# A change to a kernel

A Trainium2 kernel in raw Bass. Each change is traced through the code before it is run; then its result is given, and at the end why.

## The inputs

From the reference program:

~~~python
kernel_name = 'mk_adj_resnorm_d2_adj_r2_a765ba'
_drawn_inputs = setup_inputs
def setup_inputs(seed: int=0):
    np.random.seed(seed)
    _w = jnp.asarray
    def _rec_inputs():
        import jax
        import jax.numpy as jnp
        _gk = jax.random.key(seed)
        x = -0.0005207 + 1.001 * jax.random.normal(jax.random.fold_in(_gk, 1), (2048, 256), jnp.float32)
        _w = (1.0 + jnp.arange(2048, dtype=jnp.float32)) ** (-0.5)
        _w = _w / _w.mean()
        _pij = jnp.clip(0.00195312 * _w[:, None] * _w[None, :], 0.0, 1.0)
        _a = jax.random.uniform(jax.random.fold_in(_gk, 2), (2048, 2048)) < _pij
        adj = _a.astype(jnp.int32)
        return (x, adj)
    x, adj = _rec_inputs()
    def _L0_gnn_setup():
        import jax, jax.numpy as jnp
        import numpy as np
        HEAD_SIZE = 8
        QK_DIM = 256
        V_DIM = 256
        N = 2048
        ATT_DIM = QK_DIM // HEAD_SIZE
        SCALE = ATT_DIM ** (-0.5)
        NEG_FILL = jnp.float32(-9000000000000000.0)
        key = jax.random.key(seed)
        k1, k2, k3, k4 = jax.random.split(key, 4)
        x1 = jax.random.normal(k1, (N, QK_DIM), dtype=jnp.float32)
        x2 = jax.random.normal(k2, (N, QK_DIM), dtype=jnp.float32)
        v = jax.random.normal(k3, (N, V_DIM), dtype=jnp.float32)
        adj = jax.random.randint(k4, (N, N), 0, 2, dtype=jnp.int32)
        return {'x1': x1, 'x2': x2, 'v': v, 'adj': adj}
    _L0_gnn_all = _L0_gnn_setup()
    _L0_gnn_in = {k: v for k, v in _L0_gnn_all.items() if k in ('x2', 'v')}
    del _L0_gnn_all
    def _L1_gnn_setup():
        import jax, jax.numpy as jnp
        import numpy as np
        B, IN_F, OUT_F, H = (1024, 256, 256, 8)
        D = OUT_F // H
        key = jax.random.key(seed)
        ks = jax.random.split(key, 4)
        x = jax.random.normal(ks[0], (B, IN_F), dtype=jnp.float32)
        W_w = jax.random.normal(ks[1], (OUT_F, IN_F), dtype=jnp.float32) * (1.0 / np.sqrt(IN_F))
        W_b = jnp.zeros((OUT_F,), dtype=jnp.float32)
        a = jax.random.normal(ks[2], (2 * D, 1), dtype=jnp.float32) * 0.1
        adj = jax.random.randint(ks[3], (B, B), 0, 2, dtype=jnp.int32)
        return {'x': x, 'adj': adj, 'W_w': W_w, 'W_b': W_b, 'a': a}
    _L1_gnn_all = _L1_gnn_setup()
    _L1_gnn_in = {k: v for k, v in _L1_gnn_all.items() if k in ('W_w', 'W_b', 'a')}
    del _L1_gnn_all
    return {'x': x, 'adj': adj, 'L0_gnn_x2': _L0_gnn_in['x2'], 'L0_gnn_v': _L0_gnn_in['v'], 'L1_gnn_W_w': _L1_gnn_in['W_w'], 'L1_gnn_W_b': _L1_gnn_in['W_b'], 'L1_gnn_a': _L1_gnn_in['a']}
def setup_inputs(seed=0):
    import zlib
    import numpy as np
    out = dict(_drawn_inputs(seed))
    spreads = {'L1_gnn_W_b': (0.0, 0.1)}
    factors = {}
    for name, (base, spread) in spreads.items():
        noise = np.random.default_rng([zlib.crc32(name.encode()), seed]).standard_normal(out[name].shape)
        drawn = base * np.exp(spread * noise) if base else spread * noise
        out[name] = jnp.asarray(drawn.astype(out[name].dtype))
    for name, factor in factors.items():
        out[name] = (out[name] * factor).astype(out[name].dtype)
    return out
~~~

## The kernel

This version passes the check below. Parts that the changes do not touch are left out, as marked.

~~~python
from contextlib import ExitStack
import concourse.bass as bass
from concourse import mybir
F32 = mybir.dt.float32
BF16 = mybir.dt.bfloat16
I32 = mybir.dt.int32
I16 = mybir.dt.int16
ALU = mybir.AluOpType
ACT = mybir.ActivationFunctionType
AX_X = mybir.AxisListType.X
ts = bass.ts
P = 128
H = 8
# ... lines 14 to 21 left out
TOP = 8
RUN = 16
RING = (24, 44)
# ... lines 25 to 37 stand in the diff
TURN_ON = 7
# ... lines 39 to 48 left out
class Steps:
    def __init__(self, eng, sem, base=0):
        self.eng, self.sem, self.base, self.n = eng, sem, base, 0
    def did(self, ins):
        ins.then_inc(self.sem, 1)
        self.n += 1
    def wait(self, but=0):
        if self.base + self.n - but > 0:
            self.eng.wait_ge(self.sem, self.base + self.n - but)
# ... lines 58 to 74 stand in the diff
        self.order_of = [[t for g in groups for t in GROUPS[g]] for groups in self.groups]
        self.ks, self.qs = [[], []], [[], []]
        for layer, groups in enumerate(self.groups):
            q = k = 0
            for g in groups:
                self.ks[layer].append(k)
# ... lines 81 to 91 stand in the diff
                    m = 2 if c + 1 < self.C[g] and q % RING[layer] != RING[layer] - 1 else 1
                    pairs.append((c, m))
# ... lines 94 to 99 left out
        self.pieces = {}
        i = 0
# ... lines 102 to 119 stand in the diff
            self.pens_at.append((at, at + P + 2 * x))
            at += 2 * P + 3 * x
# ... lines 122 to 125 left out
    def reports_by(self, b):
        return sum(self.reports[:self.reporting(b) + 1])
    def weighed_into(self, b):
        n0 = self.batch0[1, 0]
        return b % WEIGHTED[0] if b < n0 else (b - n0) % WEIGHTED[1]
# ... lines 131 to 134 left out
    def stored(self, layer, q):
        i = [i for i, q0 in enumerate(self.qs[layer]) if q0 <= q][-1]
        return self.q0[self.groups[layer][i]] + q - self.qs[layer][i]
    def tile_of(self, layer, k):
        return self.order.index(self.order_of[layer][k])
    def turn_of_k(self, layer, k):
        return [i for i, k0 in enumerate(self.ks[layer]) if k0 <= k][-1]
# ... lines 142 to 156 stand in the diff
            return g + (q - self.q0[g]) // 4 + 1
        return g + 1 + (3 if g > BIG_GROUP else 0)
# ... lines 159 to 165 stand in the diff
    def put(self, engine, time, rank, stage, *after, lag=0.08, holds=None, frees=None):
        after = {a for a in after if a}
        rank += LATER.get(stage[:2], LATER.get(stage[0], 0.0))
        if stage[0] in self.last:
            after.add(self.last[stage[0]])
        self.last[stage[0]] = stage
        self.stages[stage] = (engine, time, rank, after, lag, holds, frees)
# ... lines 173 to 176 left out
        for stage in done:
# ... lines 178 to 186 left out
        for stage, (_, _, _, after, _, _, _) in self.stages.items():
# ... lines 188 to 195 left out
        for stage, n in missing.items():
            if n == 0:
                able[self.stages[stage][0]].append(stage)
        out, self.begins, self.ends = [], {}, {}
# ... lines 200 to 222 left out
def all_stages(plan):
    NG, NK, NQ = len(GROUPS), len(plan.order), plan.n_chunks
    o = Order()
    put = o.put
    parts_of = [4 if SEGS[t] > 4 else 2 for t in plan.order]
    where = [(layer, g, i) for layer in range(2) for g in range(NG) for i in range(len(plan.batches[layer, g]))]
# ... lines 229 to 232 left out
    def listed(q):
        g = plan.group_of_q(q)
# ... lines 235 to 242 stand in the diff
        _, g, i = where[b]
        return ("score", 0, g, i // 2 * 2)
    def last_sums(layer, k):
        return ("sums",) + [w for w in where if w[0] == layer and k in plan.ended_in(*w)][0]
    def list_stages(g):
        n, k0, rank = len(GROUPS[g]), plan.k0[g], g - AHEAD
# ... lines 249 to 269 left out
        for i in range(len(plan.pen_turns[g])):
# ... lines 271 to 277 stand in the diff
    def gather_stages(layer, turn):
        for q in range(plan.qs[layer][turn], plan.qs[layer][turn] + plan.C[plan.groups[layer][turn]]):
# ... lines 280 to 286 left out
    def edge_stages(layer, turn):
        g = plan.groups[layer][turn]
        n, rank = layer * NG + turn, 100 * layer + turn
        early = rank - (1.3 if layer else 0.3)
        b0, nb = plan.batch0[layer, turn], len(plan.batches[layer, turn])
        last = ("weigh",) + where[b0 + nb - 1]
        if layer == 0:
# ... lines 294 to 298 left out
            for i in range(0, nb, 2):
                some = plan.batches[0, g][i:i + 2]
                c = some[-1][0] + some[-1][1]
                put("DVE", 0.65 * sum(m for _, m in some) + 0.03, rank, ("score", 0, g, i), ("queries", g, i + len(some) - 1), ("gather", 0, plan.q0[g] + c - 1),
# ... lines 303 to 314 stand in the diff
        put("ACT", 0.35, early, ("exp", layer, turn), ("scan", layer, turn), ("back",) + divmod(n - 1, NG) if n else None)
        put("PE", 0.35, early, ("back", layer, turn), ("exp", layer, turn))
        for i, (c0, m) in enumerate(plan.batches[layer, turn]):
# ... lines 318 to 321 left out
            for k in firsts:
                before = layer * NK + k - 2
# ... lines 324 to 327 left out
    def tile_stages(layer, k, rank):
        end = last_sums(layer, k)
        if layer == 0:
# ... lines 331 to 333 left out
            put("DVE" if ends_layer(k) else "ACT", 0.4 if ends_layer(k) else 0.65, rank - 0.3, ("normed", k), ("shift", k))
# ... lines 335 to 341 stand in the diff
            if k == plan.k0[g] + len(GROUPS[g]) - 1:
# ... lines 343 to 369 left out
    for g in range(NG):
        put("PE", 0.035 * plan.C[g] + 0.15, g + 2, ("turn_src", g), ("spread", g), holds="pt")
        put("DVE", 0.025 * plan.C[g] + 0.1, -50, ("add_src", g), ("turn_src", g), frees="pt")
# ... lines 373 to 380 stand in the diff
    for g in range(NG):
        gather_stages(1, g)
        edge_stages(1, g)
    for k in range(NK):
# ... lines 385 to 391 stand in the diff
    same = [i for i in range(n) if bank_of(i) == bank_of(n)]
    return plan.batch0[divmod(same[-1] + 1, len(GROUPS))] if same else 0
def general_pass(nc, block, x, xT, adj, kT, v, wT, w_b, a, out, sdT_dram, needed, out_stored, seen):
    N, C = x.shape
# ... lines 396 to 400 left out
        def sb(name, shape, dt=F32):
            return ctx.enter_context(nc.sbuf_tensor(name, shape, dt))
# ... lines 403 to 415 left out
        score = sb("score", [P, N])
# ... lines 417 to 438 left out
        const_ready = sem("const_ready")
# ... lines 440 to 668 left out
def edge_pass(nc, block, x, adj, kv, w_nat, wT, w_b, a, out, table, needed, out_stored):
    seen = {}
    N, C = x.shape
# ... lines 672 to 674 left out
    CV = H * D1
# ... lines 676 to 678 left out
    plan = Plan()
    NG = len(GROUPS)
    MAXG = max(len(g) for g in GROUPS)
    MAXK = max(KEEP)
    M0 = TOP * SEGS[BIG_TILE] * 2
    with ExitStack() as ctx:
        def sb(name, shape, dt=F32):
            return ctx.enter_context(nc.sbuf_tensor(name, shape, dt))
# ... lines 687 to 691 left out
        identb = sb("e_identb", [P, P], BF16)
        row_no = sb("e_row_no", [P, P])
# ... lines 694 to 697 left out
        tile_base = sb("e_tile_base", [P, NT])
        caps = sb("e_caps", [P, NT])
# ... lines 700 to 713 left out
        xres = sb("e_xres", [P, NT, C])
        left = sb("e_left", [P, 2, 2, MAXG, C])
# ... lines 716 to 720 left out
        src_parts = sb("e_src_parts", [P, 3, NT, H])
        search = sb("e_search", [P, PLACES_AHEAD, P])
# ... lines 723 to 727 left out
        far = sb("e_far", [P, 2, 8 * P], BF16)
        sign_row = sb("e_sign_row", [P, NT, 2])
        signs = sign_row[:, :, 0]
        row_of = sb("e_row_of", [P, plan.n_chunks])
# ... lines 732 to 735 left out
        slot_hi = sb("e_slot_hi", [P, 2, MAXG * (MAXK + 3)], BF16)
        slot_lo = sb("e_slot_lo", [P, 2, MAXG * (MAXK + 3)], BF16)
# ... lines 738 to 741 left out
        end = sb("e_end", [P, NT])
        filled = sb("e_filled", [P, NT])
        half = sb("e_half", [P, NT])
        middle = sb("e_middle", [P, NT])
# ... lines 746 to 749 left out
        rank0 = sb("e_rank0", [P, M0], BF16)
        hi0 = sb("e_hi0", [P, M0], BF16)
        lo0 = sb("e_lo0", [P, M0], BF16)
# ... lines 753 to 760 left out
        match = sb("e_match", [P, 16 * MAXK])
# ... lines 762 to 768 stand in the diff
        ring_flat = ring[:].rearrange("p r c -> p (r c)")
# ... lines 770 to 772 left out
        score = sb("e_score", [P, 2, 18, H])
# ... lines 774 to 779 left out
        weighted = [weighted_0[:, i, :] for i in range(WEIGHTED[0])] + [left_flat[:, C + i * 2 * CV:C + (i + 1) * 2 * CV] for i in range(WEIGHTED[1] - WEIGHTED[0])]
# ... lines 781 to 799 left out
        pt = psum("e_pt", [P, 512])
        pq = [psum(f"e_pq{i}", [P, 512]) for i in range(2)]
        po = [psum(f"e_po{i}", [P, 512]) for i in range(2)]
# ... lines 803 to 807 left out
        def s(name):
            if name not in S:
                S[name] = sem("e_" + name)
            return S[name]
# ... lines 812 to 816 left out
        turns_before, src_turns_before = {}, {}
        u = u_src = 0
        for stage in stages:
# ... lines 820 to 824 left out
                u_src += 1
# ... lines 826 to 837 stand in the diff
            if layer == 0:
# ... lines 839 to 845 stand in the diff
        def lens(g):
# ... lines 847 to 850 left out
        def pens_at(g, i):
            at = plan.pens_at[g][i]
            return at, at + P + (2 - i) * REACH[g]
        def width(g):
# ... lines 855 to 864 stand in the diff
        def codes_of(ap):
            return ap.bitcast(I16).rearrange("p k (c e) -> p k c e", e=2)[:, :, :, 0]
        def upper(ap):
            return ap.bitcast(BF16).rearrange("p k (c e) -> p k c e", e=2)[:, :, :, 1]
# ... lines 869 to 919 left out
        def _(pool):
# ... lines 921 to 926 left out
            nc.gpsimd.affine_select(out=below[:], in_=ones[:], compare_op=ALU.is_gt, fill=0.0, base=0,
                                    pattern=[[1, P]], channel_multiplier=-1).then_inc(s("const_ready"), 1)
            nc.gpsimd.affine_select(out=ident[:], in_=ident[:], compare_op=ALU.not_equal, fill=1.0, base=0,
                                    pattern=[[-1, P]], channel_multiplier=1).then_inc(s("const_ready"), 1)
            nc.gpsimd.iota(edge_at[:], pattern=[[P, 16]], base=0, channel_multiplier=1, allow_small_or_imprecise_dtypes=True).then_inc(s("const_ready"), 1)
# ... lines 932 to 940 stand in the diff
            nc.gpsimd.memset(kth[:], 0.0).then_inc(s("const_ready"), 1)
            nc.gpsimd.memset(mean_w[:], 1.0 / N).then_inc(s("const_ready"), 1)
            own.did(nc.gpsimd.memset(flags[:], 0.0))
            nc.gpsimd.memset(a_spread[:], 0.0).then_inc(s("cleared"), 1)
            nc.gpsimd.memset(w_ext[:, :, 0:CV], 0.0).then_inc(s("cleared"), 1)
            nc.gpsimd.memset(b_row[:, 0:CV], 0.0).then_inc(s("cleared"), 1)
            pool.wait_ge(s("cleared"), 3)
            nc.gpsimd.memset(b_row[:, 0:CV].rearrange("p (h e) -> p h e", e=D1)[:, :, D:D1], 1.0).then_inc(s("cleared"), 1)
# ... lines 949 to 955 stand in the diff
                    if q >= RING[layer]:
                        pool.wait_ge(s("weighted_ready"), plan.batch_of[layer, q - RING[layer]] + 1)
# ... lines 958 to 1053 left out
        def _(act):
            own = Steps(act, s("act_step"))
            nc.scalar.preload_act_table_set("natural_log_exp_and_others")
            for stage in stages:
                if stage[0] == "sign":
# ... lines 1059 to 1061 left out
                    nc.scalar.activation(val_signs[:, k % 2, :], adj_tile[:, k % 2, :], ACT.Sign, accum_out=signs[:, k:k + 1]).then_inc(s("sgn_ready"), 1)
                elif stage[0] == "count":
                    g = stage[1]
                    n, k0, _, _ = lens(g)
# ... lines 1066 to 1072 stand in the diff
                    K = KEEP[g]
# ... lines 1074 to 1095 left out
                elif stage[0] == "copy_big":
# ... lines 1097 to 1099 left out
                    nc.scalar.copy(slot_e[:, c % 2, :], place_banks[c % 2][:, 0:2 * M0]).then_inc(s("slots_copied"), 1)
                elif stage[0] == "copy_pens":
                    g, i = stage[1:3]
                    CH = plan.C[g] * H
                    n = pens_at(g, plan.pen_turns[g][i][-1])[1] - pens_at(g, plan.pen_turns[g][i][0])[0]
                    at = pens_at(g, plan.pen_turns[g][i][0])[0]
# ... lines 1106 to 1116 stand in the diff
                        nc.scalar.copy(w_ext[:, k, CV:CX], pj[:, k * 2 * H:(k + 1) * 2 * H]).then_inc(s("w_ready"), 1)
                    nc.scalar.copy(b_row[:, CV:CX], pj[0:3, 4 * H:6 * H]).then_inc(s("w_ready"), 1)
                elif stage[0] == "copy_mean":
                    act.wait_ge(s("mean_summed"), stage[1] + 1)
                    at_least(act, "sums_read", stage[1] * NT)
                    nc.scalar.activation(mean_row[:], pj[:, 0:CV], ACT.Copy, scale=(1.0, 1.0 / N)[stage[1]]).then_inc(s("mean_ready"), 1)
                elif stage[0] == "exp":
                    layer, turn = stage[1:3]
                    g, n, _, _, _ = turns(layer, turn)
                    CH = plan.C[g] * H
# ... lines 1127 to 1192 left out
        def _(pe):
            for stage in stages:
                if stage[0] == "prefix":
                    g = stage[1]
                    n, k0, _, _ = lens(g)
                    pe.wait_ge(s("const_ready"), N_BELOW)
# ... lines 1199 to 1205 stand in the diff
                    n, k0, q0, C_g = lens(g)
                    W = width(g)
                    pe.wait_ge(s("slots_ready"), g + 1)
# ... lines 1209 to 1222 stand in the diff
                    if c == 1:
# ... lines 1224 to 1232 stand in the diff
                    pe.wait_ge(s("const_ready"), N_CONST)
                    pe.wait_ge(s("flags_ready"), g + 1)
                    turn_bank_free(pe, stage)
                    at = 0
                    for which in plan.pen_turns[g][i]:
                        some = flags[:, g % 2, which, :]
# ... lines 1239 to 1242 left out
                        last = nc.tensor.matmul(pt[0:CH, at + P:at + P + X], some[:, 2 * H:2 * H + CH], identb[:, 0:X], start=True, stop=True)
# ... lines 1244 to 1254 stand in the diff
                    pe.wait_ge(s("w_loaded"), 16 * N_W)
# ... lines 1256 to 1277 left out
                elif stage[0] == "queries":
                    _, g, i = stage
                    _, k0, q0, _ = lens(g)
                    b = plan.batch0[0, g] + i
                    c0, m = plan.batches[0, g][i]
                    if i == 0:
# ... lines 1284 to 1293 stand in the diff
                    _, k0, q0, C_g = lens(g)
# ... lines 1295 to 1302 stand in the diff
                    g, n, _, _, _ = turns(layer, turn)
                    CH = plan.C[g] * H
# ... lines 1305 to 1311 left out
                elif stage[0] == "back":
                    layer, turn = stage[1:3]
                    g, n, _, _, _ = turns(layer, turn)
                    CH = plan.C[g] * H
# ... lines 1316 to 1324 left out
                elif stage[0] == "sums":
                    layer, turn, i = stage[1:4]
# ... lines 1327 to 1346 stand in the diff
                    k = stage[1]
                    pe.wait_ge(s("normed"), k + 1)
# ... lines 1349 to 1355 left out
                elif stage[0] == "project":
                    k = stage[1]
                    pe.wait_ge(s("w_ready"), 3)
                    pe.wait_ge(s("turns_copied"), turns_before["turn_norm", k] + 1)
                    if k < NT - 1:
# ... lines 1361 to 1367 stand in the diff
                    last.then_inc(s("h_summed"), 1)
# ... lines 1369 to 1373 left out
        def _(dve):
# ... lines 1375 to 1389 left out
            for stage in stages:
# ... lines 1391 to 1458 left out
                elif stage[0] == "place":
                    g = stage[1]
                    n, k0, _, _ = lens(g)
                    K, W = places(g), width(g)
# ... lines 1463 to 1466 left out
                    dve.wait_ge(s("const_ready"), N_LIST)
# ... lines 1468 to 1470 left out
                    v.tensor_tensor(mid[:, ks], off, middle[:, ks], ALU.add).then_inc(s("mid_ready"), 1)
# ... lines 1472 to 1480 stand in the diff
                    K, W = places(g), width(g)
                    ks = slice(k0, k0 + n)
# ... lines 1483 to 1583 left out
                elif stage[0] == "scan":
                    layer, turn = stage[1:3]
                    g, n, _, _, _ = turns(layer, turn)
                    CH, X = plan.C[g] * H, REACH[g]
# ... lines 1588 to 1600 left out
                    v.tensor_tensor(shifted[0:CH, :], turned[0:CH, P:2 * P], run[0:CH, X:X + P], ALU.subtract).then_inc(s("shifted_ready"), 1)
                    dve.wait_ge(s("shifted_ready"), n + 1)
                elif stage[0] == "add_src":
                    g = stage[1]
                    _, _, q0, C_g = lens(g)
# ... lines 1606 to 1620 stand in the diff
                    b = plan.batch0[layer, turn] + i
                    c0, m = plan.batches[layer, turn][i]
                    at = (q0 + c0) % RING[layer]
# ... lines 1624 to 1641 left out
                    v.tensor_scalar(xres[:, k, :], y[:, k % 4, :], neg_mean[:, one], rstd[:, one], ALU.add, ALU.mult).then_inc(s("normed"), 1)
# ... lines 1643 to 1654 left out
                elif stage[0] == "refine":
# ... lines 1656 to 1666 left out
                    v.tensor_tensor(shift[:, two], neg_mean[:, two], rstd[:, two], ALU.mult).then_inc(s("refined"), 1)
# ... lines 1668 to 1674 stand in the diff
                elif stage[0] == "needed":
# ... lines 1676 to 1680 left out
    return seen
# ... lines 1682 to 1689 stand in the diff
            with nc.Block() as block:
                seen = edge_pass(nc, block, x, adj, kv, w_nat, wT, w_b, a, out, table, needed[:], [even, odd])
                general_pass(nc, block, x, xT, adj, kT, v, wT, w_b, a, out, sdT_dram, needed[:], [even, odd], seen)
def kernel(x, adj, L0_gnn_x2, L0_gnn_v, L1_gnn_W_w, L1_gnn_W_b, L1_gnn_a):
# ... lines 1694 to 1705 left out
    for name, arr in laid_out.items():
        arr = np.ascontiguousarray(arr)
        arrays[f"in_{name}"] = arr
        args.append(nc.dram_tensor(f"in_{name}", arr.shape, mybir.dt.from_np(arr.dtype), kind="ExternalInput").ap())
    N, C = x.shape
# ... lines 1711 to 1715 left out
~~~

## The check

Each version is built for the chip and then run in the instruction-level simulator with its race detector on. The run must end, and the outputs must be finite and agree with the reference within bounds. A version can fail by a data race, a semaphore race, a deadlock, NaN or inf, wrong values, a read of memory that it has not written, or a refusal by the build. The simulator fills memory that was never written with NaN and refuses most reads of bytes that still belong to an earlier tile.

## Change 1, to the kernel above

~~~diff
--- before.py
+++ after.py
@@ -25,13 +25,14 @@
 TURNED = 24
 WEIGHTED = (3, 10)
 PLACES_AHEAD = 64
-CHUNKS = (16, 8, 6, 5, 5, 4, 4, 4, 4, 4, 3, 3, 3, 3, 3, 3)
+SLOTS = (2048, 1024, 760, 648, 559, 508, 469, 450, 425, 405, 373, 358, 344, 333, 325, 315)
 SEGS = (16,) + (8,) * 2 + (4,) * 7 + (2,) * 6
 BIG_TILE = 0
-GROUPS = ((1,), (0,), (10, 11, 12, 13), (6, 7, 8, 9), (4, 5), (2, 3), (14, 15))
+BIG_CHUNKS = SLOTS[BIG_TILE] // P
+GROUPS = ((1,), (0,), (10, 11, 12, 13), (7, 8, 9), (4, 5, 6), (2, 3), (14, 15))
 KEEP = (24, 0, 16, 16, 24, 24, 16)
 BIG_GROUP = 1
-SECOND = (2, 3, 4, 5, 1, 0, 6)
+SECOND = (0, 1, 2, 3, 4, 5, 6)
 REACH = (32, 128, 32, 32, 32, 32, 32)
 RUN_ON = 10
 LAND_ON = 4
@@ -58,17 +59,17 @@
 class Plan:
     def __init__(self):
         self.order = [t for g in GROUPS for t in g]
-        self.k0, self.q0, self.C, self.c_first, self.first = [], [], [], {}, {}
+        self.k0, self.q0, self.C, self.start, self.c_first, self.c_end = [], [], [], {}, {}, {}
         q = k = 0
         for g in GROUPS:
             self.k0.append(k)
             self.q0.append(q)
-            c = 0
+            at = 0
             for t in g:
-                self.c_first[t], self.first[t] = c, q + c
-                c += CHUNKS[t]
-            self.C.append(c)
-            q += c
+                self.start[t], self.c_first[t], self.c_end[t] = at, at // P, (at + SLOTS[t] - 1) // P + 1
+                at += SLOTS[t]
+            self.C.append(self.c_end[g[-1]])
+            q += self.C[-1]
             k += len(g)
         self.n_chunks = q
         self.groups = (tuple(range(len(GROUPS))), SECOND)
@@ -81,11 +82,20 @@
                 self.qs[layer].append(q)
                 q += self.C[g]
                 k += len(GROUPS[g])
+        self.sels, self.sel_of = [[], []], [{}, {}]
+        for layer, groups in enumerate(self.groups):
+            for turn, g in enumerate(groups):
+                for i, t in enumerate(GROUPS[g]):
+                    for c in range(self.c_first[t], self.c_end[t]):
+                        q = self.qs[layer][turn] + c
+                        self.sel_of[layer].setdefault(q, []).append(len(self.sels[layer]))
+                        self.sels[layer].append((q, self.ks[layer][turn] + i, i, c == self.c_end[t] - 1))
+        self.n_sel = len(self.sels[0])
         self.batches, self.batch0, self.batch_of, self.reports = {}, {}, {}, []
         for layer in range(2):
             for i, g in enumerate(self.groups[layer]):
                 self.batch0[layer, i] = len(self.reports)
-                ends = [self.c_first[t] + CHUNKS[t] for t in GROUPS[g]]
+                ends = [self.c_end[t] for t in GROUPS[g]]
                 pairs, c = [], 0
                 while c < self.C[g]:
                     q = self.qs[layer][i] + c
@@ -102,18 +112,19 @@
         for g in range(len(GROUPS)):
             self.pieces[g] = []
             for t in GROUPS[g]:
-                for c in range(0, CHUNKS[t], 8):
-                    self.pieces[g].append((self.order.index(t), i, c, min(8, CHUNKS[t] - c)))
+                n = self.c_end[t] - self.c_first[t]
+                for c in range(0, n, 8):
+                    self.pieces[g].append((self.order.index(t), i, c, min(8, n - c)))
                     i += 1
         self.n_pieces = i
         self.quads = {}
         for g in range(len(GROUPS)):
-            quads, c = [], 0
-            while c < self.C[g]:
-                q = self.q0[g] + c
-                m = min(4, self.C[g] - c, TURNED - q % TURNED)
-                quads.append((q, m))
-                c += m
+            quads, u = [], self.sel_of[0][self.q0[g]][0]
+            end = self.sel_of[0][self.q0[g] + self.C[g] - 1][-1] + 1
+            while u < end:
+                m = min(4, end - u, TURNED - u % TURNED)
+                quads.append((u, m))
+                u += m
             self.quads[g] = quads
         self.pens_at, at = [], 0
         for x in REACH:
@@ -142,15 +153,15 @@
     def last_chunk(self, layer, k):
         i = self.turn_of_k(layer, k)
         t = self.order_of[layer][k]
-        return self.qs[layer][i] + self.c_first[t] + CHUNKS[t] - 1
+        return self.qs[layer][i] + self.c_end[t] - 1
     def pieces_by(self, g):
         return sum(len(self.pieces[i]) for i in range(g + 1))
     def group_of_k(self, k):
         return [g for g in range(len(GROUPS)) if self.k0[g] <= k][-1]
     def group_of_q(self, q):
         return [g for g in range(len(GROUPS)) if self.q0[g] <= q][-1]
-    def tile_in_group(self, g, c):
-        return [i for i, t in enumerate(GROUPS[g]) if self.c_first[t] <= c][-1]
+    def sel_first(self, t):
+        return [u for u, (q, k, _, _) in enumerate(self.sels[0]) if self.order[k] == t][0]
     def found_by(self, q):
         g = self.group_of_q(q)
         if g == BIG_GROUP:
@@ -159,7 +170,7 @@
     def ended_in(self, layer, turn, i):
         c0, m = self.batches[layer, turn][i]
         g = self.groups[layer][turn]
-        return [self.ks[layer][turn] + j for j, t in enumerate(GROUPS[g]) if c0 < self.c_first[t] + CHUNKS[t] <= c0 + m]
+        return [self.ks[layer][turn] + j for j, t in enumerate(GROUPS[g]) if c0 < self.c_end[t] <= c0 + m]
 class Order:
     def __init__(self):
         self.stages, self.last = {}, {}
@@ -235,8 +246,9 @@
         return ("find_big", (q - plan.q0[g]) // 4 * 4 + 3) if g == BIG_GROUP else ("find", g)
     def turned(layer, q):
         if layer:
-            return ("choose", q)
-        return [("copy_edges", a, m) for g in range(NG) for a, m in plan.quads[g] if a <= q < a + m][0]
+            return ("choose", plan.sel_of[1][q][-1])
+        u = plan.sel_of[0][q][-1]
+        return [("copy_edges", a, m) for g in range(NG) for a, m in plan.quads[g] if a <= u < a + m][0]
     def last_pens(name, g):
         return (name, g, len(plan.pen_turns[g]) - 1)
     def scored(b):
@@ -271,7 +283,7 @@
             put("PE", 0.3, rank, ("turn_pens", g, i), ("flags", g), holds="pt")
             put("ACT", 0.4, rank, ("copy_pens", g, i), ("turn_pens", g, i), frees="pt")
         if g == BIG_GROUP:
-            for c in range(CHUNKS[BIG_TILE]):
+            for c in range(BIG_CHUNKS):
                 put("PE", 0.6, rank, ("move_big", c), ("find", g), ("copy_big", c - 2) if c >= 2 else ("copy_w",) if c else None)
                 put("ACT", 0.55, rank, ("copy_big", c), ("move_big", c), ("find_big", c - 2) if c >= 2 else None)
                 put("DVE", 0.68, rank, ("find_big", c), ("copy_big", c))
@@ -303,12 +315,12 @@
                     ("turn", 0, g - 2) if g >= 2 else None)
             scores = o.last["score"]
         else:
-            put("DVE", 0.65, early, ("score", 1, turn), ("add_src", g), ("gather", 1, (plan.qs[1][turn] + plan.C[g] - 1) | 1), ("turn",) + divmod(n - 2, NG))
+            put("DVE", 0.65, early, ("score", 1, turn), ("add_src", g), ("gather", 1, min((plan.qs[1][turn] + plan.C[g] - 1) | 1, NQ - 1)), ("turn",) + divmod(n - 2, NG))
             scores = ("score", 1, turn)
-        for q, m in plan.quads[g] if layer == 0 else []:
-            put("PE", 0.08 * m + 0.08, rank + 0.5, ("turn_edges", q, m), ("move", g), holds="pt")
-            before = ("sums",) + where[plan.batch_of[0, q + m - 1 - TURNED]] if q + m > TURNED else None
-            put("ACT", 0.1 * m + 0.1, rank + 0.5, ("copy_edges", q, m), ("turn_edges", q, m), before, frees="pt")
+        for u, m in plan.quads[g] if layer == 0 else []:
+            put("PE", 0.08 * m + 0.08, rank + 0.5, ("turn_edges", u, m), ("move", g), holds="pt")
+            before = ("sums",) + where[plan.batch_of[0, plan.sels[0][u + m - 1 - TURNED][0]]] if u + m > TURNED else None
+            put("ACT", 0.1 * m + 0.1, rank + 0.5, ("copy_edges", u, m), ("turn_edges", u, m), before, frees="pt")
         one_before = bank_before(plan, n)
         put("PE", 0.7, early, ("turn", layer, turn), scores, one_before and ("weigh",) + where[one_before - 1], listed(NQ - 1) if n == NG - 1 else None)
         put("DVE", 2.0 if g == BIG_GROUP else 1.4, early, ("scan", layer, turn), ("turn", layer, turn), last_pens("copy_pens", g), ("exp",) + divmod(n - 1, NG) if n else None)
@@ -335,7 +347,7 @@
             bank = None if k == NK - 1 else "pt"
             put("PE", 0.5, rank - 0.2, ("turn_norm", k), ("normed", k), scored(len(plan.reports) // 2 - 1) if bank is None else None, holds=bank)
             put("ACT", 0.65, rank - 0.3, ("copy_norm", k), ("turn_norm", k), ("project", k - 2) if k >= 2 else None, frees=bank)
-            put("PE", 1.5 if k < 8 else 1.95, rank - 0.2, ("project", k), ("copy_norm", k), None if bank is None else ("evac", k - 1) if k else ("copy_big", CHUNKS[BIG_TILE] - 1))
+            put("PE", 1.5 if k < 8 else 1.95, rank - 0.2, ("project", k), ("copy_norm", k), None if bank is None else ("evac", k - 1) if k else ("copy_big", BIG_CHUNKS - 1))
             put("ACT", 0.45, rank - 0.3, ("evac", k), ("project", k), ("store", k - 2) if k >= 2 else None)
             put("SP", 0.5, rank - 2, ("store", k), ("evac", k), lag=2.2)
             g = plan.group_of_k(k)
@@ -373,8 +385,8 @@
     put("DVE", 0.25, 90, ("column_sums",), ("copy_norm", NK - 1))
     put("PE", 1.4, 90, ("mean_h",), ("column_sums",), ("evac", NK - 1))
     put("ACT", 0.45, 90, ("copy_mean", 1), ("mean_h",), ("fill", 0, NK - 1))
-    for q in range(NQ):
-        put("DVE", 0.2, 97, ("choose", q), ("normed", NK - 1))
+    for u in range(plan.n_sel):
+        put("DVE", 0.2, 97, ("choose", u), ("normed", NK - 1))
     put("POOL", 1.6, 60, ("bad",), ("place", NG - 1), ("check", NG - 1))
     put("PE", 0.2, 95, ("bad_sum",), ("bad",), ("copy_mean", 1))
     put("DVE", 0.2, 95, ("needed",), ("bad_sum",))
@@ -385,7 +397,7 @@
         tile_stages(1, k, 100 + plan.turn_of_k(1, k))
     return o.flat()
 def ends_layer(k):
-    return k >= len(CHUNKS) - len(GROUPS[-1])
+    return k >= len(SLOTS) - len(GROUPS[-1])
 def bank_of(n):
     return 1 if n >= len(GROUPS) - 1 and (n - len(GROUPS) + 1) % 2 == 0 else 0
 def bank_before(plan, n):
@@ -762,7 +774,7 @@
         col_f = sb("e_col_f", [P, 16])
         col_i = sb("e_col_i", [P, plan.n_chunks], I32)
         flags = sb("e_flags", [P, 2, 2, 18 * H], BF16)
-        sel_rows = sb("e_sel_rows", [P, plan.n_chunks * P], BF16)
+        sel_rows = sb("e_sel_rows", [P, plan.n_sel * P], BF16)
         sel_edges = sb("e_sel_edges", [P, TURNED, P])
         pens = sb("e_pens", [P, plan.pens_width], BF16)
         ring = sb("e_ring", [P, RING[0], C + CV])
@@ -826,12 +838,14 @@
         def turn_bank_free(eng, stage):
             at_least(eng, "turns_copied", turns_before[stage])
             at_least(eng, "src_added", src_turns_before[stage])
-        def edges_turned(q):
-            return [turns_before[st] for st in turns_before if st[0] == "turn_edges" and st[1] <= q < st[1] + st[2]][0]
+        def edges_turned(u):
+            return [turns_before[st] for st in turns_before if st[0] == "turn_edges" and st[1] <= u < st[1] + st[2]][0]
         def pens_turned(g):
             return turns_before["turn_pens", g, len(plan.pen_turns[g]) - 1]
-        def sel(q):
-            return sel_rows[:, q * P:(q + 1) * P]
+        def sel(u):
+            return sel_rows[:, u * P:(u + 1) * P]
+        def tiles_in(layer, q):
+            return [(u, *plan.sels[layer][u][1:]) for u in plan.sel_of[layer][q]]
         def landing(layer, q):
             return ring_loaded[q % RING[0] if layer == 0 else q % RING[1] // 2]
         def arrived(eng, layer, q):
@@ -839,7 +853,8 @@
                 eng.wait_ge(landing(0, q), 16 * (q // RING[0] + 1))
             else:
                 before = len([i for i in range(plan.n_chunks) if i % RING[0] == q % RING[1] // 2])
-                eng.wait_ge(landing(1, q), 16 * before + 32 * (q // RING[1] + 1))
+                both = 32 if q | 1 < plan.n_chunks else 16
+                eng.wait_ge(landing(1, q), 16 * before + 32 * (q // RING[1]) + both)
         def at_least(eng, name, n):
             if n > 0:
                 eng.wait_ge(s(name), n)
@@ -855,10 +870,10 @@
             return 3 if g == BIG_GROUP else KEEP[g] + (4 if paired(g) else 3)
         def places(g):
             return 0 if g == BIG_GROUP else KEEP[g]
-        def selection(layer, q, m):
-            if layer and q < PLACES_AHEAD:
-                return search[:, q:q + m, :]
-            at = q - PLACES_AHEAD if layer else q % TURNED
+        def selection(layer, u, m):
+            if layer and u < PLACES_AHEAD:
+                return search[:, u:u + m, :]
+            at = u - PLACES_AHEAD if layer else u % TURNED
             return sel_edges[:, at:at + m, :]
         def codes_in(ap):
             return ap.bitcast(I16).rearrange("p (n e) -> p n e", e=2)[:, :, 0]
@@ -932,9 +947,14 @@
             nc.gpsimd.iota(place_no[:], pattern=[[1, MAXK]], base=0, channel_multiplier=0, allow_small_or_imprecise_dtypes=True).then_inc(s("const_ready"), 1)
             nc.gpsimd.iota(row_no[:], pattern=[[1, P]], base=1, channel_multiplier=0, allow_small_or_imprecise_dtypes=True).then_inc(s("const_ready"), 1)
             nc.gpsimd.iota(sign_row[:, :, 1], pattern=[[0, NT]], base=1, channel_multiplier=1, allow_small_or_imprecise_dtypes=True).then_inc(s("const_ready"), 1)
+            pool.wait_ge(s("const_ready"), 7)
+            for g in GROUPS:
+                for t in g[1::2]:
+                    k = plan.order.index(t)
+                    nc.gpsimd.iota(sign_row[:, k:k + 1, 1], pattern=[[0, 1]], base=1 + P, channel_multiplier=1, allow_small_or_imprecise_dtypes=True).then_inc(s("const_ready"), 1)
             nc.gpsimd.iota(part_no[:], pattern=[[0, 1]], base=0, channel_multiplier=1, allow_small_or_imprecise_dtypes=True).then_inc(s("const_ready"), 1)
             for k, t in enumerate(plan.order):
-                nc.gpsimd.memset(tile_base[:, k:k + 1], float(P * plan.c_first[t])).then_inc(s("const_ready"), 1)
+                nc.gpsimd.memset(tile_base[:, k:k + 1], float(plan.start[t])).then_inc(s("const_ready"), 1)
             nc.gpsimd.indirect_dma_start(out=xres[:, 0, :], out_offset=None, in_=x, in_offset=bass.IndirectOffsetOnAxis(ap=first_rows[:], axis=0)).then_inc(x_loaded[0], 16)
             pool.wait_ge(s("const_ready"), 3)
             nc.gpsimd.tensor_copy(identb[:], ident[:]).then_inc(s("const_ready"), 1)
@@ -949,7 +969,7 @@
             nc.gpsimd.memset(eps[:], EPS).then_inc(s("const_ready"), 1)
             nc.gpsimd.memset(minus_half[:], -0.5).then_inc(s("const_ready"), 1)
             for k, t in enumerate(plan.order):
-                nc.gpsimd.memset(caps[:, k:k + 1], float(P * CHUNKS[t]) + 0.75).then_inc(s("const_ready"), 1)
+                nc.gpsimd.memset(caps[:, k:k + 1], float(plan.start[t] % P + SLOTS[t]) + 0.75).then_inc(s("const_ready"), 1)
             for stage in stages:
                 if stage[0] == "gather":
                     _, layer, q = stage
@@ -1066,7 +1086,12 @@
                     ks = slice(k0, k0 + n)
                     act.wait_ge(s("sgn_ready"), k0 + n)
                     own.did(nc.scalar.activation(half[:, ks], signs[:, ks], ACT.Copy, bias=-0.25, scale=0.5))
-                    nc.scalar.activation(middle[:, ks], signs[:, ks], ACT.Copy, bias=0.5, scale=0.5).then_inc(s("counted"), 1)
+                    for k in range(k0, k0 + n):
+                        ins = nc.scalar.activation(middle[:, k:k + 1], signs[:, k:k + 1], ACT.Copy, bias=0.5 + plan.start[plan.order[k]] % P, scale=0.5)
+                        if k == k0 + n - 1:
+                            ins.then_inc(s("counted"), 1)
+                        else:
+                            own.did(ins)
                 elif stage[0] == "check":
                     g = stage[1]
                     n, k0, _, _ = lens(g)
@@ -1106,11 +1131,11 @@
                     act.wait_ge(s("edges_turned"), turns_before["turn_pens", g, i] + 1)
                     nc.scalar.copy(pens[0:CH, at:at + n], pt[0:CH, 0:n]).then_inc(s("turns_copied"), 1)
                 elif stage[0] == "copy_edges":
-                    _, q, m = stage
-                    act.wait_ge(s("edges_turned"), turns_before["turn_edges", q, m] + 1)
-                    if q + m > TURNED:
-                        act.wait_ge(s("sums_done"), plan.reports_by(plan.batch_of[0, q + m - 1 - TURNED]))
-                    nc.scalar.copy(selection(0, q, m).rearrange("p c r -> p (c r)"), pt[:, 0:m * P]).then_inc(s("turns_copied"), 1)
+                    _, u, m = stage
+                    act.wait_ge(s("edges_turned"), turns_before["turn_edges", u, m] + 1)
+                    if u + m > TURNED:
+                        act.wait_ge(s("sums_done"), plan.reports_by(plan.batch_of[0, plan.sels[0][u + m - 1 - TURNED][0]]))
+                    nc.scalar.copy(selection(0, u, m).rearrange("p c r -> p (c r)"), pt[:, 0:m * P]).then_inc(s("turns_copied"), 1)
                 elif stage[0] == "copy_w":
                     act.wait_ge(s("w_summed"), 1)
                     for k in range(2):
@@ -1199,7 +1224,7 @@
                     pe.wait_ge(s("sgn_ready"), k0 + n)
                     at_least(pe, "list_read", g)
                     if g == BIG_GROUP + 1:
-                        pe.wait_ge(s("slots_copied"), CHUNKS[BIG_TILE])
+                        pe.wait_ge(s("slots_copied"), BIG_CHUNKS)
                     nc.tensor.matmul(pl[:, 0:n], below[:], signs[:, k0:k0 + n], start=True, stop=True).then_inc(s("off_summed"), 1)
                 elif stage[0] == "move":
                     g = stage[1]
@@ -1209,14 +1234,15 @@
                     pe.wait_ge(s("sel_ready"), plan.pieces_by(g))
                     pe.wait_ge(s("mid_ready"), g + 1)
                     for c in range(C_g):
-                        i = plan.tile_in_group(g, c)
                         to = pl[:, c * W:(c + 1) * W]
-                        nc.tensor.matmul(to, sel(q0 + c), slot_hi[:, g % 2, i * W:(i + 1) * W], start=True, stop=False)
-                        last = nc.tensor.matmul(to, sel(q0 + c), slot_lo[:, g % 2, i * W:(i + 1) * W], start=False, stop=True)
+                        some = tiles_in(0, q0 + c)
+                        for u, _, i, _ in some:
+                            nc.tensor.matmul(to, sel(u), slot_hi[:, g % 2, i * W:(i + 1) * W], start=u == some[0][0], stop=False)
+                            last = nc.tensor.matmul(to, sel(u), slot_lo[:, g % 2, i * W:(i + 1) * W], start=False, stop=u == some[-1][0])
                     last.then_inc(s("list_moved"), 1)
                 elif stage[0] == "move_big":
                     c = stage[1]
-                    q = plan.q0[BIG_GROUP] + c
+                    u = plan.sel_first(BIG_TILE) + c
                     if c == 0:
                         pe.wait_ge(s("rank_ready"), 1)
                         pe.wait_ge(s("list_read"), BIG_GROUP + 1)
@@ -1224,9 +1250,9 @@
                         pe.wait_ge(s("w_ready"), 3)
                     at_least(pe, "slots_copied", c - 1)
                     bank = place_banks[c % 2]
-                    nc.tensor.matmul(bank[:, 0:M0], sel(q), rank0[:], start=True, stop=True)
-                    nc.tensor.matmul(bank[:, M0:2 * M0], sel(q), hi0[:], start=True, stop=False)
-                    nc.tensor.matmul(bank[:, M0:2 * M0], sel(q), lo0[:], start=False, stop=True).then_inc(s("slots_moved"), 1)
+                    nc.tensor.matmul(bank[:, 0:M0], sel(u), rank0[:], start=True, stop=True)
+                    nc.tensor.matmul(bank[:, M0:2 * M0], sel(u), hi0[:], start=True, stop=False)
+                    nc.tensor.matmul(bank[:, M0:2 * M0], sel(u), lo0[:], start=False, stop=True).then_inc(s("slots_moved"), 1)
                 elif stage[0] == "turn_pens":
                     g, i = stage[1:3]
                     CH, X = plan.C[g] * H, REACH[g]
@@ -1244,11 +1270,11 @@
                         at += P + X
                     last.then_inc(s("edges_turned"), 1)
                 elif stage[0] == "turn_edges":
-                    _, q, m = stage
+                    _, u, m = stage
                     pe.wait_ge(s("const_ready"), N_CONST)
                     turn_bank_free(pe, stage)
                     for j in range(m):
-                        last = nc.tensor.matmul(pt[:, j * P:(j + 1) * P], sel(q + j), identb[:], start=True, stop=True)
+                        last = nc.tensor.matmul(pt[:, j * P:(j + 1) * P], sel(u + j), identb[:], start=True, stop=True)
                     last.then_inc(s("edges_turned"), 1)
                 elif stage[0] == "sum_w":
                     pe.wait_ge(s("mean_ready"), 1)
@@ -1284,10 +1310,12 @@
                         pe.wait_ge(s("parts_ready"), g + 1)
                     at_least(pe, "queries_read", b - 1)
                     for j in range(m):
-                        at = plan.tile_in_group(g, c0 + j)
-                        x_parts = [xres[:, k0 + at:k0 + at + 1, :], left[:, g % 2, 0, at:at + 1, :], left[:, g % 2, 1, at:at + 1, :]]
-                        for part in range(3):
-                            last = nc.tensor.matmul(pq[b % 2][:, j * C:(j + 1) * C], sel(q0 + c0 + j), upper(x_parts[part])[:, 0, :], start=(part == 0), stop=(part == 2))
+                        some = tiles_in(0, q0 + c0 + j)
+                        for u, k, at, _ in some:
+                            x_parts = [xres[:, k:k + 1, :], left[:, g % 2, 0, at:at + 1, :], left[:, g % 2, 1, at:at + 1, :]]
+                            for part in range(3):
+                                last = nc.tensor.matmul(pq[b % 2][:, j * C:(j + 1) * C], sel(u), upper(x_parts[part])[:, 0, :],
+                                                        start=(u == some[0][0] and part == 0), stop=(u == some[-1][0] and part == 2))
                     last.then_inc(s("queries_moved"), 1)
                 elif stage[0] == "turn_src":
                     g = stage[1]
@@ -1295,8 +1323,9 @@
                     pe.wait_ge(s("src_parts_ready"), g + 1)
                     turn_bank_free(pe, stage)
                     for c in range(C_g):
-                        k = k0 + plan.tile_in_group(g, c)
-                        last = nc.tensor.matmul(pt[:, c * 3 * H:(c + 1) * 3 * H], sel(q0 + c), upper(src_parts[:, :, k, :]), start=True, stop=True)
+                        some = tiles_in(0, q0 + c)
+                        for u, k, _, _ in some:
+                            last = nc.tensor.matmul(pt[:, c * 3 * H:(c + 1) * 3 * H], sel(u), upper(src_parts[:, :, k, :]), start=u == some[0][0], stop=u == some[-1][0])
                     last.then_inc(s("src_turned"), 1)
                 elif stage[0] == "turn":
                     layer, turn = stage[1:3]
@@ -1327,20 +1356,14 @@
                     g, _, k0, q0, _ = turns(layer, turn)
                     b = plan.batch0[layer, turn] + i
                     c0, m = plan.batches[layer, turn][i]
-                    for j in range(m):
-                        c = c0 + j
-                        q = q0 + c
-                        k = k0 + plan.tile_in_group(g, c)
+                    pe.wait_ge(s("weighted_ready"), b + 1)
+                    for j, u, k, final in [(j, u, k, final) for j in range(m) for u, k, _, final in tiles_in(layer, q0 + c0 + j)]:
                         n = layer * NT + k
-                        t = plan.order_of[layer][k]
-                        final = c == plan.c_first[t] + CHUNKS[t] - 1
-                        if j == 0:
-                            pe.wait_ge(s("weighted_ready"), b + 1)
                         if layer == 0:
-                            pe.wait_ge(s("turns_copied"), edges_turned(q) + 1)
+                            pe.wait_ge(s("turns_copied"), edges_turned(u) + 1)
                         else:
-                            pe.wait_ge(s("chosen"), q + 1)
-                        last = nc.tensor.matmul(po[n % 2][:, 0:CV], selection(layer, q, 1)[:, 0, :], weighted[plan.weighed_into(b)][:, j * CV:(j + 1) * CV], start=False, stop=final)
+                            pe.wait_ge(s("chosen"), u + 1)
+                        last = nc.tensor.matmul(po[n % 2][:, 0:CV], selection(layer, u, 1)[:, 0, :], weighted[plan.weighed_into(b)][:, j * CV:(j + 1) * CV], start=False, stop=final)
                     if plan.reports[b]:
                         last.then_inc(s("sums_done"), 1)
                 elif stage[0] == "turn_norm":
@@ -1361,7 +1384,7 @@
                         at_least(pe, "h_ready", k)
                     if k == 0:
                         pe.wait_ge(s("bias_split"), 1)
-                        pe.wait_ge(s("slots_copied"), CHUNKS[BIG_TILE])
+                        pe.wait_ge(s("slots_copied"), BIG_CHUNKS)
                     nc.tensor.matmul(row_bank(k)[:, 0:CX], onesb, b_parts, start=True, stop=False)
                     for j in range(2):
                         last = nc.tensor.matmul(row_bank(k)[:, 0:CX], xts[k % 2][:, j * P:(j + 1) * P], w_ext[:, j, :], start=False, stop=(j == 1))
@@ -1472,9 +1495,9 @@
                     st.did(v.tensor_copy(slots_g[:, :, K + 1:K + 3], sign_row[:, ks, :]))
                 elif stage[0] == "select":
                     _, k, i, c0, n = stage
-                    q = plan.first[plan.order[k]] + c0
+                    u = plan.sel_first(plan.order[k]) + c0
                     dve.wait_ge(s("far_ready"), i + 1)
-                    v.tensor_scalar(sel_rows[:, q * P:(q + n) * P], far[:, i % 2, 0:n * P], half[:, k:k + 1], None, ALU.is_le).then_inc(s("sel_ready"), 1)
+                    v.tensor_scalar(sel_rows[:, u * P:(u + n) * P], far[:, i % 2, 0:n * P], half[:, k:k + 1], None, ALU.is_le).then_inc(s("sel_ready"), 1)
                 elif stage[0] == "pack":
                     g = stage[1]
                     n, k0, _, _ = lens(g)
@@ -1606,15 +1629,20 @@
                     dve.wait_ge(s("src_turned"), src_turns_before["turn_src", g] + 1)
                     v.tensor_reduce(src[:, q0:q0 + C_g, :], pt[:, 0:C_g * 3 * H].rearrange("p (c i h) -> p c h i", i=3, h=H), AX_X, ALU.add).then_inc(s("src_added"), 1)
                 elif stage[0] == "choose":
-                    q = stage[1]
-                    if q == 0:
+                    u = stage[1]
+                    if u == 0:
                         st.wait()
                         dve.wait_ge(s("const_ready"), N_CONST)
                         dve.wait_ge(s("vals_read"), NT)
                         dve.wait_ge(s("sel_ready"), plan.n_pieces)
-                    elif q == PLACES_AHEAD:
+                    elif u == PLACES_AHEAD:
                         dve.wait_ge(s("sums_done"), plan.batch0[1, 0])
-                    v.tensor_scalar(selection(1, q, 1)[:, 0, :], row_no[:], row_of[:, plan.stored(1, q):plan.stored(1, q) + 1], None, ALU.is_equal).then_inc(s("chosen"), 1)
+                    q, _, i, _ = plan.sels[1][u]
+                    row = row_of[:, plan.stored(1, q):plan.stored(1, q) + 1]
+                    if i % 2:
+                        v.tensor_scalar(selection(1, u, 1)[:, 0, :], row_no[:], row, -float(P), ALU.subtract, ALU.is_equal).then_inc(s("chosen"), 1)
+                    else:
+                        v.tensor_scalar(selection(1, u, 1)[:, 0, :], row_no[:], row, None, ALU.is_equal).then_inc(s("chosen"), 1)
                 elif stage[0] == "weigh":
                     layer, turn, i = stage[1:4]
                     _, n, _, q0, _ = turns(layer, turn)
@@ -1668,7 +1696,7 @@
                     dve.wait_ge(s("refined"), j + 1)
                 elif stage[0] == "column_sums":
                     dve.wait_ge(s("turns_copied"), turns_before["turn_norm", NT - 1] + 1)
-                    dve.wait_ge(s("slots_moved"), CHUNKS[BIG_TILE])
+                    dve.wait_ge(s("slots_moved"), BIG_CHUNKS)
                     st.did(v.memset(manyb, float(N)))
                     v.tensor_reduce(x_sum[:], x_sums[:], AX_X, ALU.add).then_inc(s("columns_summed"), 1)
                     st.wait()
@@ -1682,8 +1710,8 @@
 N_BELOW = 2
 N_W = 13
 DIAG_STEP = 20
-N_LIST = 26
-N_CONST = 45
+N_LIST = 32
+N_CONST = 51
 def resnorm_gnn(nc, x, xT, adj, kv, kT, v, w_nat, wT, w_b, a, out, table, sdT_dram):
     with nc.sbuf_tensor("needed", [1, 1], I32) as needed:
         with nc.semaphore("out_stored_even") as even, nc.semaphore("out_stored_odd") as odd:
~~~

### Trace

1. Hunks in order.
   - Constants: `SLOTS` replaces `CHUNKS`, `GROUPS` is regrouped, `SECOND` becomes the identity.
   - Plan: `start`, `c_end`, `sels`, `sel_of`, `n_sel`; pieces, quads, `last_chunk`, `ended_in`.
   - Stages: `choose` and `turn_edges`/`copy_edges` are keyed by selection u; the layer-1 gather index is clamped.
   - Buffers and helpers: `sel_rows` sized by `n_sel`; `edges_turned`, `sel`, `tiles_in`, `arrived`, `selection`.
   - Pool: six iotas on `sign_row`, plus `tile_base` and `caps`. ACT: `middle` per column, and `copy_edges`.
   - PE: `move`, `move_big`, `turn_edges`, `queries`, `turn_src`, `sums`. DVE: `select`, `choose`. `N_LIST` 32, `N_CONST` 51.

2. Geometry.
   - Group sums of slots: 1024, 2048, 373+358+344+333 = 1408, 450+425+405 = 1280, 559+508+469 = 1536, 760+648 = 1408, 325+315 = 640.
   - C = 8, 16, 11, 10, 12, 11, 5, so 73 chunks.
   - Selections: 8, 16, 3+4+4+3 = 14, 4+4+4 = 12, 5+5+4 = 14, 6+6 = 12, 3+3 = 6, so `n_sel` = 82.
   - Selections of a tile are consecutive. In a shared chunk the last selection of one tile sits next to the first of the following tile, so `sel_first(...) + c0` and the quad ranges address the right columns.

3. Sizes.
   - `search` holds u 0..63 and `sel_edges` then holds 82-64 = 18 of 24 slots.
   - `sel_rows` grows from 78 to 82 blocks of 256 bytes, 1 KiB, while `n_chunks` arrays shrink.
   - C*H peaks at 128. `turn_src` uses 16*24 = 384 columns. `move` for group 4 uses 12*27 = 324 columns, and `slot_hi` needs 3*27 = 81 of 108. All fit.

4. Are capacities large enough? The expected edges per row tile are about 4 times the weight sum: tile 0 about 1950 of 2048, tile 1 861 of 1024, tile 2 662 of 760, tile 4 491 of 559, tile 10 321 of 373, tile 15 264 of 315. The margins are near three standard deviations for the shrunk tiles. An overflow is compared with `caps` in "bad" and feeds `needed`, beside which `general_pass` stands. This gives no certain wrong value.

5. Constant counters. The printed sequence before the new wait ends with edge_at, place_no, row_no, sign_row. `N_BELOW` = 2 and the identb wait at 3 place `ident` third, so `sign_row` is increment 7. `pool.wait_ge(s("const_ready"), 7)` therefore orders the overlapping second write after the first. The loop `g[1::2]` picks 11, 13, 8, 5, 3, 15: six increments. 26+6 = 32 and 45+6 = 51 match. The `place` reader waits for `N_LIST`, which covers all six.

6. Positions. `middle` gains start % P and `mid` is off plus middle. For tile 11, start 373 gives offset 117 and first chunk 2, so 2*128+117 = 373. Its `select` pieces begin at chunk 2. `tile_base` holds 373, the absolute place, matching the base-0 `edge_at`. `caps` gets 117+358+0.75, in the same frame as `mid`. The lines combining `tile_base` are left out; the two frames printed are each self-consistent.

7. Row numbers. Odd-position tiles carry 129..256. Even selection tests row_no == row, values 1..128. Odd selection tests row_no - row == -128, so row = row_no + 128. Adjacent tiles differ in parity, and a zero padding row matches neither. Numbers up to 256 are exact in bf16. The operands are SBUF fp32 plus an immediate on VectorE, which is legal.

8. Does a shared chunk break PSUM accumulation? In `move`, tile i's hi has start True, its lo has start False, then the second tile adds with start False; stop comes only on the last lo. `queries` starts only at first u and part 0. `turn_src` starts only at first u. Each region completes before the next start in that bank, so cleared bits (the Trainium skill's PSUM page: `first_mm` clears the whole bank's bits) never hit an open sum. In `sums`, consecutive k alternate `po[n % 2]`, so the ending and beginning tiles use different banks. The code selecting `firsts` is left out; `c_first` now names the shared chunk, so a rule built on it asks for the fill at the right batch.

9. Ring of turned edges. For u+m > 24, the copy waits for the batch of selection u+m-25. `sels` order equals the order of `sums`, so the highest overwritten slot covers the lower ones. Quads never cross a multiple of 24, so slices stay within the buffer. For layer 1, u = 64 first waits for `sums_done` at `batch0[1, 0]`. How `reports` is filled is left out, so equality of that count with layer 0's reports cannot be recomputed.

10. Odd chunk total. q = 72 has no partner. `landing(1, 72)` is index 28//2 = 14; layer-0 chunks there are 14, 38, 62, worth 48. Chunks 28 and 29 give 32, and 72 gives 16: total 96. The wait is 48+32+16 = 96. For q = 70, index 13, both of 70 and 71 exist and 32 is asked. The score stage clamps to NQ-1, so no missing stage is named. This closes a possible hang.

11. ACT `middle` columns. Non-last columns increment `act_step`; only the last increments `counted`. Can DVE see column k0 unwritten? The Trainium skill's PSUM page calls the ScalarE queue strict FIFO and says an engine-attached update fires on completion. These are equal-shaped small activations on one queue, so the last one's `counted` stands behind the earlier ones. The skill does not explicitly state write completion order between ACT instructions, so some doubt stays about the race detector.

12. `SECOND` as identity. The big group moves from turn 5 (n = 12) to turn 1 (n = 8). `bank_of` gives 1 for both. `stored`, `qs`, `ks` and `order_of` all derive from `groups`, and `ends_layer` still names k 14 and 15, the last group in either layer.

13. Weighing. No printed line yields a certain failure. The riskiest new access is the shared-chunk choice of rows, closed by the parity offset and `N_LIST` = 32; the `middle` handoff is next, resting on ACT FIFO completion. The forecast is a pass, with doubt left for unseen report counts and the detector's view of `counted`.

Verdict before the run: it passes the check (chance of passing: 73 in 100).

### Result

The version passed the check. It also gave the right result on a Trainium2 chip.

## Why change 1 passed

A near version deadlocked:

~~~text
DeadlockException: Deadlock detected!
simulate(): machine quiescent with 10 timeline(s) still parked — deadlock:
  The program has branches, so an instruction said to be still to come may never run.
  Core 0: PE is stuck at I-2156 (EventSemaphore, just before kernel.py:1294): e_const_ready (Sem144) is 51 and must be >= 52. Everything found on this core that adds to it has run; PL I-245 (Memset, kernel.py:972) is the last in program order.
  Core 0: SP is stuck at I-77 (DMACopy, kernel.py:896): e_sgn_ready (Sem138) is 3 and must be >= 4. ACT I-1209 (Activation, kernel.py:1082) would add 1, but comes 11 instructions after I-1191, where ACT is stuck; 12 more instructions would add to it.
[cut]
~~~

From that version to this one:

~~~diff
--- before.py
+++ after.py
@@ -1711,6 +1711,6 @@
 N_W = 13
 DIAG_STEP = 20
-N_LIST = 33
-N_CONST = 52
+N_LIST = 32
+N_CONST = 51
 def resnorm_gnn(nc, x, xT, adj, kv, kT, v, w_nat, wT, w_b, a, out, table, sdT_dram):
     with nc.sbuf_tensor("needed", [1, 1], I32) as needed:
~~~

The count is the easiest thing to break. The change adds increments of `const_ready`, and PE and DVE wait for `N_CONST`. The loop `for t in g[1::2]` picks tiles 11, 13, 8, 5, 3 and 15, so six iotas are added: 26 becomes 32 and 45 becomes 51.

The printed Pool code bears out the total, with one increment in the left-out lines. Counted from `below`, its increments are `below`, `ident`, `edge_at`, `place_no`, `row_no` and `sign_row` (6), the six iotas (12), `part_no` (13), sixteen `tile_base` memsets (29), `identb` (30), `kth` (31), `mean_w` (32), `eps` (33), `minus_half` (34) and sixteen `caps` memsets (50). Lines 921 to 926 are left out; the message's 51 leaves them one increment, so `below` is the second and `sign_row` the seventh.

The near version had 33 and 52. Its message says that PE waits for `e_const_ready` >= 52 at 51, with everything that adds to it already run and the Memset PL I-245 last. The wait of 33 could still be met, since the count reaches 51; 52 could not. SP's wait on `e_sgn_ready` is likely a follow-on, because ACT, which would add to it, is itself stuck. The rule comes from the code and the message: a threshold must not exceed the increments that can run before it.

The new values themselves hold because adjacent tiles in a group differ in parity. `1 + P` numbers odd ones 129 to 256, and `choose` subtracts accordingly. `pool.wait_ge(s("const_ready"), 7)` orders the overlapping rewrite after the first iota.

The trace in hindsight. The forecast was right. Step 5 decided it, with six increments, 32 and 51. It matched them to the old constants rather than adding up the whole printed Pool sequence, which gives 50 when counted from `below`, and 51 with the one increment in the left-out lines. Its placing of `sign_row` at increment 7 needs one increment in the left-out lines, and with that one the printed sequence ends at 51, as the message shows.

Step 12 is false: "from turn 5 (n = 12)" should be turn 4, n = 11, since the old `SECOND` is (2, 3, 4, 5, 1, 0, 6). "`bank_of` gives 1 for both" is also false: n = 11 gives 0 and n = 8 gives 1.

Steps 6, 8 and 9 rested partly on left-out lines. The passing run settles for these inputs the doubts about `firsts` and report counts, and shows that the detector accepts the `counted` handoff in step 11.

To carry over. When a change adds initialisation instructions that increment a shared semaphore, expand the loops and recount every threshold on it from the first increment to the last. Check also that each threshold still covers the writes its reader needs.
